# A change to a kernel

A Trainium2 kernel in raw Bass. Each change is traced through the code before it is run; then its result is given, and at the end why.

## The inputs

From the reference program:

~~~python
kernel_name = 'mk_prb_d1_jaxref_r8_7fc496'
~~~

The reference program's inputs, by name, type and shape:

~~~text
L0_attn_x: float32 [16, 256, 256]
L0_attn_Wq: float32 [256, 256]
L0_attn_Wkv: float32 [256, 64]
L0_attn_Wk: float32 [64, 256]
L0_attn_Wv: float32 [64, 256]
L0_attn_Wo: float32 [256, 256]
L0_ffn_gate_W_packed: int32 [2048, 128]
L0_ffn_gate_scales: float32 [2048, 8]
L0_ffn_up_W_packed: int32 [2048, 128]
L0_ffn_up_scales: float32 [2048, 8]
L0_ffn_down_W_packed: int32 [256, 1024]
L0_ffn_down_scales: float32 [256, 64]
~~~

## The kernel

This version passes the check below.

~~~python
import numpy as np
import concourse.bass as bass
import concourse.mybir as mybir
from concourse.alu_op_type import AluOpType as ALU
from contextlib import ExitStack
ACT = mybir.ActivationFunctionType
F32, F16, U16, I32 = mybir.dt.float32, mybir.dt.float16, mybir.dt.uint16, mybir.dt.int32
P = 128
B, S, D = 16, 256, 256
H, HD = 16, 16
L = 64
WINDOW, PERSIST = 128, 16
MLP, BLOCK = 2048, 32
TT = S // P
KT = D // P
STEPS = 16
CHUNKS = MLP // (2 * P)
IN_FLIGHT = 4
GROUPS = 4
EPS = 1e-5
UP = 256.0
DOWN = 1.0 / UP
MLP_UP = 64.0
MLP_DOWN = 1.0 / MLP_UP
MASKED = -1e30
GELU_CUBE = 0.044715
GELU_SLOPE = 0.7978845608028654
GATE, UPW, DOWNW = range(3)
def head_of(step):
    group, quadrant = divmod(step, 4)
    return 8 * (group // 2) + 2 * quadrant + group % 2
def some(count):
    return not isinstance(count, int) or count > 0
def layer(nc, x, wq, wkv, wk, wv, wo, packed, scales, out):
    ctx = ExitStack()
    with ctx:
        def sb(name, shape, dtype=F32):
            return ctx.enter_context(nc.sbuf_tensor(name, shape, dtype))
        def bank(name):
            return ctx.enter_context(nc.psum_tensor(name, [P, 512], F32))
        def sem(name):
            return ctx.enter_context(nc.semaphore(name))
        ident = sb("ident", [P, P])
        mask = sb("mask", [P, 3 * P])
        x_in = sb("x_in", [P, TT, D])
        x_res = sb("x_res", [P, TT, D])
        bn = sb("bn", [P, TT, 6])
        mv = sb("mv", [P, TT, 2])
        nm = sb("nm", [P, TT])
        ve = sb("ve", [P, TT])
        minus_half = sb("minus_half", [P, TT])
        rstd = sb("rstd", [P, TT])
        xn = sb("xn", [P, TT, D])
        xT_hi = sb("xT_hi", [P, 2, KT, S], F16)
        xT_lo = sb("xT_lo", [P, 2, KT, S], F16)
        A_WQ, A_WKV, A_WK, A_WV, A_WO, A_END = 0, 512, 768, 1024, 1280, 1792
        aw = sb("aw", [P, A_END])
        aw_hi = sb("aw_hi", [P, A_END], F16)
        aw_lo = sb("aw_lo", [P, A_END], F16)
        lat = sb("lat", [P, S], F16)
        q_pieces = sb("q_pieces", [P, 2, 2, S], F16)
        k_pieces = sb("k_pieces", [P, 2, 2, S], F16)
        q_stack = sb("q_stack", [P, 2, H // 4, 2 * S], F16)
        k_stack = sb("k_stack", [P, 2, H // 4, 2 * S], F16)
        v_pad = sb("v_pad", [P, 2, TT, H, 2 * HD])
        s_neg = sb("s_neg", [P, 2, 3 * P])
        nmax = sb("nmax", [P, 2, TT])
        probs = sb("probs", [P, 2, 3 * P])
        rowsum = sb("rowsum", [P, 2, TT])
        rrow = sb("rrow", [P, 2, TT])
        pT = sb("pT", [P, 8, 3 * P])
        o_hi = sb("o_hi", [P, 2, S], F16)
        o_lo = sb("o_lo", [P, 2, S], F16)
        sq = sb("sq", [P, 2, S])
        poly = sb("poly", [P, 2, S])
        th = sb("th", [P, 2, S])
        gelu = sb("gelu", [P, 2, S])
        inter = sb("inter", [P, 2, S])
        i_hi = sb("i_hi", [P, 4, S], F16)
        i_lo = sb("i_lo", [P, 4, S], F16)
        ffn = sb("ffn", [P, TT * D])
        o_sb = sb("o_sb", [P, TT * D])
        pk = sb("pk", [P, IN_FLIGHT, 3 * S], I32)
        sc = sb("sc", [P, IN_FLIGHT, 3 * S])
        code = sb("code", [P, 2, 3 * S], U16)
        sign = sb("sign", [P, 2, 2, 3 * S], U16)
        low = sb("low", [P, 2, 3 * S], F16)
        wf = sb("wf", [P, 2, 2, 3 * S])
        w_hi = sb("w_hi", [P, CHUNKS, 2, 3, S], F16)
        w_lo = sb("w_lo", [P, CHUNKS, 2, 3, S], F16)
        q_dram = nc.dram_tensor("q_rows", [2, P, 4, 2 * S], F16, kind="Internal").ap()
        k_dram = nc.dram_tensor("k_rows", [2, P, 4, 2 * S], F16, kind="Internal").ap()
        gu = [bank("gu0"), bank("gu1")]
        acc = bank("acc")
        sc_ps = bank("sc_ps")
        pT_ps = bank("pT_ps")
        o_ps = bank("o_ps")
        m0 = bank("m0")
        m1 = bank("m1")
        aw_loaded, aw_hi_done, aw_ready = [sem("aw_loaded0"), sem("aw_loaded1")], sem("aw_hi_done"), sem("aw_ready")
        pk_loaded = [sem(f"pk_loaded{c}") for c in range(CHUNKS)]
        decode = sem("decode")
        w_float = [sem(f"w_float{c}") for c in range(CHUNKS)]
        w_signed, w_hi_done, w_ready = sem("w_signed"), sem("w_hi_done"), sem("w_ready")
        const_step, const_ready = sem("const_step"), sem("const_ready")
        passed = sem("passed")
        x_loaded, res_loaded = sem("x_loaded"), sem("res_loaded")
        bn_done, aggr_done, stats_ready = sem("bn_done"), sem("aggr_done"), sem("stats_ready")
        rstd_done, xn_ready = sem("rstd_done"), sem("xn_ready")
        x_transposed, x_hi_done, x_split = sem("x_transposed"), sem("x_hi_done"), sem("x_split")
        lat_done, lat_hi_done, lat_split = sem("lat_done"), sem("lat_hi_done"), sem("lat_split")
        q_done, q_hi_done, q_split = sem("q_done"), sem("q_hi_done"), sem("q_split")
        k_done, k_hi_done, k_split = sem("k_done"), sem("k_hi_done"), sem("k_split")
        v_done, v_stored = sem("v_done"), sem("v_stored")
        q_rows_stored, k_rows_stored = sem("q_rows_stored"), sem("k_rows_stored")
        q_loaded, k_loaded = sem("q_loaded"), sem("k_loaded")
        scores_done, max_done, exp_done = sem("scores_done"), sem("max_done"), sem("exp_done")
        recip_done, normed = sem("recip_done"), sem("normed")
        pT_done, pT_stored, pv_done = sem("pT_done"), sem("pT_stored"), sem("pv_done")
        o_hi_done, o_split, wo_done = sem("o_hi_done"), sem("o_split"), sem("wo_done")
        gu_done, sq_done, poly_done = sem("gu_done"), sem("sq_done"), sem("poly_done")
        th_done, gelu_done, inter_done = sem("th_done"), sem("gelu_done"), sem("inter_done")
        i_hi_done, i_split, down_done = sem("i_hi_done"), sem("i_split"), sem("down_done")
        ffn_done, out_ready, out_stored = sem("ffn_done"), sem("out_ready"), sem("out_stored")
        def alone(eng):
            eng.sem_inc(passed, 1)
        x_tok = x.rearrange("b (t p) d -> b p t d", p=P)
        out_tok = out.rearrange("b (t p) d -> b p t d", p=P)
        Q_STORES, K_STORES = 1, 2
        block = ctx.enter_context(nc.Block())
        @block.sync
        def _(sp):
            def load_tokens(b):
                sp.dma_start(x_in[:, :, :], x_tok[b]).then_inc(x_loaded, 16)
            def store_rows(b, par):
                sp.wait_ge(q_split, b + 1)
                sp.dma_start(q_dram[par].rearrange("p (twice c) n -> p twice (c n)", twice=2),
                             q_pieces[:, :].rearrange("p (one c) t s -> p one (c t s)", one=1).to_broadcast([P, 2, 4 * S])).then_inc(q_rows_stored, 16)
                sp.wait_ge(k_split, b + 1)
                for first_row in range(2):
                    sp.dma_start(k_dram[par, :, first_row:4:2], k_pieces[:, :].rearrange("p c t s -> p c (t s)")).then_inc(k_rows_stored, 16)
            def load_stacks(b, par):
                sp.wait_ge(q_rows_stored, 16 * Q_STORES * (b + 1))
                sp.dma_start(q_stack[:, par, :, :], q_dram[par].rearrange("(g o d) c n -> (o d c) g n", o=2, d=HD)).then_inc(q_loaded, 16)
                sp.wait_ge(k_rows_stored, 16 * K_STORES * (b + 1))
                sp.dma_start(k_stack[:, par, :, :], k_dram[par].rearrange("(g o d) c n -> (o d c) g n", o=2, d=HD)).then_inc(k_loaded, 16)
            def batch(b, par, first, last):
                if not (first or last):
                    sp.wait_ge(xn_ready, TT * (b + 1))
                    alone(sp)
                    load_tokens(b + 1)
                if some(b):
                    sp.wait_ge(ffn_done, b)
                alone(sp)
                sp.dma_start(x_res[:, :, :], x_tok[b]).then_inc(res_loaded, 16)
                if not first:
                    if some(b):
                        sp.wait_ge(out_ready, b)
                    alone(sp)
                    sp.dma_start(out_tok[b - 1], o_sb[:, :].rearrange("p (t d) -> p t d", t=TT)).then_inc(out_stored, 16)
                if not last:
                    store_rows(b + 1, 1 - par)
                    if some(STEPS * b):
                        sp.wait_ge(scores_done, STEPS * b)
                    alone(sp)
                    load_stacks(b + 1, 1 - par)
            load_tokens(0)
            sp.dma_start(aw[:, A_WKV:A_WK].rearrange("p (t c n) -> p t c n", t=KT, c=2),
                         wkv.rearrange("(p t c) n -> p t c n", t=KT, c=1).to_broadcast([P, KT, 2, L])).then_inc(aw_loaded[0], 16)
            sp.dma_start(aw[:, A_WQ:A_WKV].rearrange("p (t n) -> p t n", t=KT),
                         wq.rearrange("(p t) n -> p t n", t=KT)).then_inc(aw_loaded[0], 16)
            def load_chunk(c):
                if c >= IN_FLIGHT:
                    sp.wait_ge(w_float[c - IN_FLIGHT], 1)
                sp.dma_start(pk[:, c % IN_FLIGHT, :], packed[:, c, :]).then_inc(pk_loaded[c], 16)
                sp.dma_start(sc[:, c % IN_FLIGHT, :],
                             scales[:, c:c + 1, :].to_broadcast([P // 16, 16, 3 * S])).then_inc(pk_loaded[c], 16)
            load_chunk(0)
            for c0, w in ((A_WK, wk), (A_WV, wv)):
                sp.dma_start(aw[:, c0:c0 + D], w.rearrange("(c l) n -> c l n", c=1).to_broadcast([2, L, D])).then_inc(aw_loaded[1], 16)
            sp.dma_start(aw[:, A_WO:A_END].rearrange("p (t n) -> p t n", t=2),
                         wo.rearrange("(t p) n -> p t n", t=2)).then_inc(aw_loaded[1], 16)
            load_chunk(1)
            store_rows(0, 0)
            load_stacks(0, 0)
            sp.wait_ge(xn_ready, TT)
            load_tokens(1)
            for c in range(2, CHUNKS):
                load_chunk(c)
            batch(0, 0, True, False)
            with sp.Fori(0, (B - 2) // 2) as it:
                batch(2 * it + 1, 1, False, False)
                batch(2 * it + 2, 0, False, False)
            batch(B - 1, 1, False, True)
            sp.wait_ge(out_ready, B)
            sp.dma_start(out_tok[B - 1], o_sb[:, :].rearrange("p (t d) -> p t d", t=TT)).then_inc(out_stored, 16)
            sp.wait_ge(out_stored, 16 * B)
        @block.gpsimd
        def _(pool):
            def scaled(c):
                pool.wait_ge(w_ready, c - 1)
                pool.wait_ge(w_signed, c + 1)
                nc.gpsimd.tensor_tensor(wf[:, c % 2], sign[:, c % 2].bitcast(F16),
                                        sc[:, c % IN_FLIGHT:c % IN_FLIGHT + 1, :].to_broadcast([P, 2, 3 * S]),
                                        ALU.mult).then_inc(w_float[c], 1)
            def weights_lo(c):
                pool.wait_ge(w_hi_done, c + 1)
                nc.gpsimd.tensor_tensor(w_lo[:, c].rearrange("p a m n -> p (a m n)"),
                                        wf[:, c % 2].rearrange("p a n -> p (a n)"),
                                        w_hi[:, c].rearrange("p a m n -> p (a m n)"), ALU.subtract).then_inc(w_ready, 1)
            def inverse_deviation(b):
                pool.wait_ge(stats_ready, 2 * (b + 1))
                nc.gpsimd.tensor_tensor(rstd[:, :], ve[:, :], minus_half[:, :], ALU.pow).then_inc(rstd_done, 1)
            def norm_tokens(b, t):
                pool.wait_ge(rstd_done, b + 1)
                if some(b):
                    pool.wait_ge(x_transposed, b)
                alone(pool)
                nc.gpsimd.tensor_scalar(xn[:, t, :], x_in[:, t, :], nm[:, t:t + 1], rstd[:, t:t + 1],
                                        ALU.add, ALU.mult).then_inc(xn_ready, 1)
            def intermediate_lo(n, i):
                pool.wait_ge(i_hi_done, n + 1)
                nc.gpsimd.tensor_tensor(i_lo[:, i % 4, :], inter[:, i % 2, :], i_hi[:, i % 4, :],
                                        ALU.subtract).then_inc(i_split, 1)
            def scale_probs(n, i):
                pool.wait_ge(recip_done, n + 1)
                alone(pool)
                r = i % 2
                nc.gpsimd.tensor_scalar(probs[:, r, 0:P], probs[:, r, 0:P], rrow[:, r, 0:1], 1.0, ALU.mult, ALU.mult)
                nc.gpsimd.tensor_scalar(probs[:, r, P:3 * P], probs[:, r, P:3 * P], rrow[:, r, 1:2], 1.0,
                                        ALU.mult, ALU.mult).then_inc(normed, 1)
            def batch(b, par, first, last):
                for i in range(STEPS):
                    n = STEPS * b + i
                    if not (first and i == 0):
                        intermediate_lo(n - 1, (i - 1) % STEPS)
                    if not first:
                        scale_probs(n, i)
                    if first and i % 2 == 1 and i // 2 + 2 < CHUNKS:
                        scaled(i // 2 + 2)
                    if i == 1 and not last:
                        inverse_deviation(b + 1)
                        norm_tokens(b + 1, 0)
                    if i == 2 and not last:
                        norm_tokens(b + 1, 1)
                    if first and i % 2 == 0 and i > 0 and i // 2 + 1 < CHUNKS:
                        weights_lo(i // 2 + 1)
            nc.gpsimd.memset(ident[:, :], 0.0).then_inc(const_step, 1)
            nc.gpsimd.memset(mask[:, :], 0.0).then_inc(const_step, 1)
            nc.gpsimd.memset(minus_half[:, :], -0.5).then_inc(const_step, 1)
            nc.gpsimd.memset(v_pad[:, :, :, :, :], 0.0).then_inc(const_ready, 1)
            pool.wait_ge(const_step, 3)
            nc.gpsimd.affine_select(out=ident[:, :], in_=ident[:, :], compare_op=ALU.not_equal, fill=1.0, base=0,
                                    pattern=[[-1, P]], channel_multiplier=1).then_inc(const_ready, 1)
            for c0 in (0, 2 * P):
                nc.gpsimd.affine_select(out=mask[:, c0:c0 + P], in_=mask[:, c0:c0 + P], compare_op=ALU.is_ge,
                                        fill=MASKED, base=0, pattern=[[-1, P]], channel_multiplier=1).then_inc(const_ready, 1)
            nc.gpsimd.affine_select(out=mask[:, P + PERSIST:2 * P], in_=mask[:, P + PERSIST:2 * P], compare_op=ALU.is_ge,
                                    fill=MASKED, base=PERSIST - (P - WINDOW) - 1, pattern=[[1, P - PERSIST]],
                                    channel_multiplier=-1).then_inc(const_ready, 1)
            inverse_deviation(0)
            norm_tokens(0, 0)
            norm_tokens(0, 1)
            weights_lo(0)
            weights_lo(1)
            batch(0, 0, True, False)
            with pool.Fori(0, (B - 2) // 2) as it:
                batch(2 * it + 1, 1, False, False)
                batch(2 * it + 2, 0, False, False)
            batch(B - 1, 1, False, True)
            intermediate_lo(STEPS * B - 1, STEPS - 1)
        @block.scalar
        def _(act):
            def hi_piece(dst, src, scale, done):
                nc.scalar.activation(dst, src, ACT.Copy, scale=scale).then_inc(done, 1)
            def weights_hi(c):
                act.wait_ge(w_float[c], 1)
                hi_piece(w_hi[:, c].rearrange("p a m n -> p (a m n)"), wf[:, c % 2].rearrange("p a n -> p (a n)"), 1.0, w_hi_done)
            def tokens_hi(b, par):
                act.wait_ge(x_transposed, b + 1)
                hi_piece(xT_hi[:, par], m0[:, :].rearrange("p (t s) -> p t s", t=KT), 1.0, x_hi_done)
            def latent_hi(b):
                if some(b):
                    act.wait_ge(v_done, b)
                act.wait_ge(lat_done, b + 1)
                hi_piece(lat[:, :], m0[:, 0:S], DOWN, lat_hi_done)
            def queries_hi(b):
                if some(b):
                    act.wait_ge(q_rows_stored, 16 * Q_STORES * b)
                act.wait_ge(q_done, b + 1)
                hi_piece(q_pieces[:, 0], m1[:, :].rearrange("p (t s) -> p t s", t=2), DOWN, q_hi_done)
            def keys_hi(b):
                if some(b):
                    act.wait_ge(k_rows_stored, 16 * K_STORES * b)
                act.wait_ge(k_done, b + 1)
                hi_piece(k_pieces[:, 0], m0[:, :].rearrange("p (t s) -> p t s", t=2), DOWN, k_hi_done)
            def values_store(b, par, t):
                act.wait_ge(v_done, b + 1)
                if some(GROUPS * (b - 1)):
                    act.wait_ge(pv_done, GROUPS * (b - 1))
                for odd in range(2):
                    dst = v_pad[:, par, t, odd:H:2, HD * odd:HD * odd + HD]
                    src = m1[:, D * t:D * t + D].rearrange("p (h d) -> p h d", d=HD)[:, odd:H:2, :]
                    hi_piece(dst, src, DOWN, v_stored)
            def attention_hi(b):
                if some(b):
                    act.wait_ge(wo_done, b)
                act.wait_ge(pv_done, GROUPS * (b + 1))
                hi_piece(o_hi[:, :, :], o_ps[:, :].rearrange("p (t s) -> p t s", t=2), 1.0, o_hi_done)
            def exponentials(n, i):
                if some(n - 1):
                    act.wait_ge(pT_done, n - 1)
                act.wait_ge(max_done, 2 * (n + 1))
                r = i % 2
                nc.scalar.activation(probs[:, r, 0:P], s_neg[:, r, 0:P], ACT.Exp, bias=nmax[:, r, 0:1], scale=-1.0,
                                     accum_out=rowsum[:, r, 0:1])
                nc.scalar.activation(probs[:, r, P:3 * P], s_neg[:, r, P:3 * P], ACT.Exp, bias=nmax[:, r, 1:2], scale=-1.0,
                                     accum_out=rowsum[:, r, 1:2]).then_inc(exp_done, 1)
            def scale_probs(n, i):
                act.wait_ge(recip_done, n + 1)
                r = i % 2
                nc.scalar.activation(probs[:, r, 0:P], probs[:, r, 0:P], ACT.Copy, scale=rrow[:, r, 0:1])
                nc.scalar.activation(probs[:, r, P:3 * P], probs[:, r, P:3 * P], ACT.Copy,
                                     scale=rrow[:, r, 1:2]).then_inc(normed, 1)
            def squares(n, i):
                act.wait_ge(gu_done, n + 1)
                nc.scalar.activation(sq[:, i % 2, :], gu[i % 2][:, 0:S], ACT.Square,
                                     scale=GELU_CUBE ** 0.5 * MLP_DOWN).then_inc(sq_done, 1)
            def tanhs(n, i):
                act.wait_ge(poly_done, n + 1)
                nc.scalar.activation(th[:, i % 2, :], poly[:, i % 2, :], ACT.Tanh, scale=GELU_SLOPE * MLP_DOWN).then_inc(th_done, 1)
            def intermediate_hi(n, i):
                if some(n - 3):
                    act.wait_ge(down_done, n - 3)
                act.wait_ge(inter_done, n + 1)
                hi_piece(i_hi[:, i % 4, :], inter[:, i % 2, :], 1.0, i_hi_done)
            def store_pT(b, i):
                n = STEPS * b + i
                if i % 4 == 0:
                    if some(GROUPS * b + i // 4 - 1):
                        act.wait_ge(pv_done, GROUPS * b + i // 4 - 1)
                act.wait_ge(pT_done, n + 1)
                nc.scalar.activation(pT[:, i % 8, :], pT_ps[:, 0:3 * P], ACT.Copy).then_inc(pT_stored, 1)
            def batch(b, par, first, last):
                for i in range(STEPS):
                    n = STEPS * b + i
                    exponentials(n, i)
                    squares(n, i)
                    if not (first and i == 0):
                        if i == 0:
                            store_pT(b - 1, STEPS - 1)
                        else:
                            store_pT(b, i - 1)
                    if i == 2 and not first:
                        attention_hi(b - 1)
                    if not last:
                        if i == 3:
                            tokens_hi(b + 1, 1 - par)
                        if i == 6:
                            latent_hi(b + 1)
                        if i == 8:
                            queries_hi(b + 1)
                        if i == 10:
                            keys_hi(b + 1)
                        if i in (11, 12):
                            values_store(b + 1, 1 - par, i - 11)
                    if first and i > 0:
                        intermediate_hi(n - 1, i - 1)
                    if first:
                        scale_probs(n, i)
                    tanhs(n, i)
                    if first and i % 2 == 0 and i > 0 and i // 2 + 1 < CHUNKS:
                        weights_hi(i // 2 + 1)
            def weights_of_attention(part, loads, c0, c1):
                act.wait_ge(aw_loaded[part], 16 * loads)
                hi_piece(aw_hi[:, c0:c1], aw[:, c0:c1], UP, aw_hi_done)
            weights_of_attention(0, 2, 0, A_WK)
            act.wait_ge(const_ready, 5)
            tokens_hi(0, 0)
            weights_of_attention(1, 3, A_WK, A_END)
            latent_hi(0)
            queries_hi(0)
            keys_hi(0)
            weights_hi(0)
            values_store(0, 0, 0)
            values_store(0, 0, 1)
            weights_hi(1)
            batch(0, 0, True, False)
            with act.Fori(0, (B - 2) // 2) as it:
                batch(2 * it + 1, 1, False, False)
                batch(2 * it + 2, 0, False, False)
            batch(B - 1, 1, False, True)
            store_pT(B - 1, STEPS - 1)
            attention_hi(B - 1)
        @block.vector
        def _(dve):
            code_all = code[:, :, :].rearrange("p a n -> p (a n)")
            low_all = low[:, :, :].rearrange("p a n -> p (a n)")
            DECODE_STEPS = 5
            def sign_all(c):
                return sign[:, c % 2].rearrange("p a n -> p (a n)")
            def extract(c):
                dve.wait_ge(pk_loaded[c], 16 * 2)
                byte = pk[:, c % IN_FLIGHT, :].bitcast(U16).rearrange("p (n two) -> p n two", two=2)[:, :, 0]
                for nibble, shift in ((0, 9), (1, 5)):
                    op = nc.vector.tensor_scalar(code[:, nibble, :], byte, shift, 0x1E00, ALU.logical_shift_left, ALU.bitwise_and)
                op.then_inc(decode, 1)
            def signs(c):
                if c >= 2:
                    dve.wait_ge(w_float[c - 2], 1)
                dve.wait_ge(decode, DECODE_STEPS * c + 1)
                nc.vector.tensor_scalar(sign_all(c), code_all, 0x1000, 3, ALU.bitwise_and, ALU.logical_shift_left).then_inc(decode, 1)
            def magnitudes(c):
                dve.wait_ge(decode, DECODE_STEPS * c + 2)
                nc.vector.tensor_scalar(code_all, code_all, 0x0E00, 0x5000, ALU.bitwise_and, ALU.bitwise_or).then_inc(decode, 1)
            def corrections(c):
                dve.wait_ge(decode, DECODE_STEPS * c + 3)
                nc.vector.tensor_scalar(low_all, code_all.bitcast(F16), -64.0, 0.0, ALU.add, ALU.min).then_inc(decode, 1)
            def corrected(c):
                dve.wait_ge(decode, DECODE_STEPS * c + 4)
                nc.vector.tensor_tensor(low_all, low_all, code_all.bitcast(F16), ALU.add).then_inc(decode, 1)
            def signed(c):
                dve.wait_ge(decode, DECODE_STEPS * c + 5)
                nc.vector.tensor_tensor(sign_all(c), sign_all(c), low_all.bitcast(U16), ALU.bitwise_xor).then_inc(w_signed, 1)
            def scaled(c):
                if some(c - 1):
                    dve.wait_ge(w_ready, c - 1)
                dve.wait_ge(w_signed, c + 1)
                nc.vector.scalar_tensor_tensor(out=wf[:, c % 2], in0=sign[:, c % 2].bitcast(F16), scalar=1.0,
                                               in1=sc[:, c % IN_FLIGHT:c % IN_FLIGHT + 1, :].to_broadcast([P, 2, 3 * S]),
                                               op0=ALU.mult, op1=ALU.mult).then_inc(w_float[c], 1)
            def lo_piece(dst, src, hi, scale, done):
                nc.vector.scalar_tensor_tensor(out=dst, in0=src, scalar=scale, in1=hi,
                                               op0=ALU.mult, op1=ALU.subtract).then_inc(done, 1)
            def stats(b):
                dve.wait_ge(x_loaded, 16 * (b + 1))
                for t in range(TT):
                    op = nc.vector.bn_stats(bn[:, t, :], x_in[:, t, :])
                op.then_inc(bn_done, 1)
            def moments(b):
                dve.wait_ge(bn_done, b + 1)
                alone(dve)
                for t in range(TT):
                    op = nc.vector.bn_aggr(mv[:, t, :], bn[:, t, :])
                op.then_inc(aggr_done, 1)
                dve.wait_ge(aggr_done, b + 1)
                nc.vector.tensor_scalar(nm[:, :], mv[:, :, 0], -1.0, None, ALU.mult).then_inc(stats_ready, 1)
                nc.vector.tensor_scalar(ve[:, :], mv[:, :, 1], EPS, None, ALU.add).then_inc(stats_ready, 1)
            def tokens_lo(b, par):
                dve.wait_ge(x_hi_done, b + 1)
                lo_piece(xT_lo[:, par], m0[:, :].rearrange("p (t s) -> p t s", t=KT), xT_hi[:, par], 1.0, x_split)
            def latent_lo(b):
                dve.wait_ge(lat_hi_done, b + 1)
                lo_piece(lat[L:P, :], m0[L:P, 0:S], lat[L:P, :], DOWN, lat_split)
            def queries_lo(b):
                dve.wait_ge(q_hi_done, b + 1)
                lo_piece(q_pieces[:, 1], m1[:, :].rearrange("p (t s) -> p t s", t=2), q_pieces[:, 0], DOWN, q_split)
            def keys_lo(b):
                dve.wait_ge(k_hi_done, b + 1)
                lo_piece(k_pieces[:, 1], m0[:, :].rearrange("p (t s) -> p t s", t=2), k_pieces[:, 0], DOWN, k_split)
            def attention_lo(b):
                dve.wait_ge(o_hi_done, b + 1)
                lo_piece(o_lo[:, :, :], o_ps[:, :].rearrange("p (t s) -> p t s", t=2), o_hi[:, :, :], 1.0, o_split)
            def add_ffn(b):
                dve.wait_ge(down_done, STEPS * (b + 1))
                dve.wait_ge(res_loaded, 16 * (b + 1))
                nc.vector.scalar_tensor_tensor(out=ffn[:, :], in0=acc[:, :], scalar=MLP_DOWN,
                                               in1=x_res[:, :, :].rearrange("p t d -> p (t d)"),
                                               op0=ALU.mult, op1=ALU.add).then_inc(ffn_done, 1)
            def add_attention(b):
                if some(16 * b):
                    dve.wait_ge(out_stored, 16 * b)
                dve.wait_ge(wo_done, b + 1)
                dve.wait_ge(ffn_done, b + 1)
                nc.vector.scalar_tensor_tensor(out=o_sb[:, :], in0=m1[:, :], scalar=DOWN, in1=ffn[:, :],
                                               op0=ALU.mult, op1=ALU.add).then_inc(out_ready, 1)
            def maxima(n, i):
                if some(n - 1):
                    dve.wait_ge(exp_done, n - 1)
                dve.wait_ge(scores_done, n + 1)
                alone(dve)
                r = i % 2
                for t, (c0, c1) in enumerate(((0, P), (P, 3 * P))):
                    nc.vector.tensor_tensor_reduce(out=s_neg[:, r, c0:c1], in0=sc_ps[:, c0:c1], in1=mask[:, c0:c1],
                                                   scale=-1.0 / HD ** 0.5, scalar=3e38, op0=ALU.add, op1=ALU.min,
                                                   accum_out=nmax[:, r, t:t + 1]).then_inc(max_done, 1)
            def reciprocals(n, i):
                dve.wait_ge(exp_done, n + 1)
                nc.vector.reciprocal(rrow[:, i % 2, :], rowsum[:, i % 2, :]).then_inc(recip_done, 1)
            def polynomial(n, i):
                dve.wait_ge(sq_done, n + 1)
                nc.vector.scalar_tensor_tensor(out=poly[:, i % 2, :], in0=sq[:, i % 2, :], scalar=1.0,
                                               in1=gu[i % 2][:, 0:S], op0=ALU.add, op1=ALU.mult).then_inc(poly_done, 1)
            def twice_gelu(n, i):
                dve.wait_ge(th_done, n + 1)
                nc.vector.scalar_tensor_tensor(out=gelu[:, i % 2, :], in0=th[:, i % 2, :], scalar=1.0,
                                               in1=gu[i % 2][:, 0:S], op0=ALU.add, op1=ALU.mult).then_inc(gelu_done, 1)
            def gated(n, i):
                if some(n - 1):
                    dve.wait_ge(i_split, n - 1)
                dve.wait_ge(gelu_done, n + 1)
                nc.vector.scalar_tensor_tensor(out=inter[:, i % 2, :], in0=gelu[:, i % 2, :], scalar=0.5 * MLP_DOWN * MLP_DOWN,
                                               in1=gu[i % 2][:, S:2 * S], op0=ALU.mult, op1=ALU.mult).then_inc(inter_done, 1)
            def intermediate_hi(n, i):
                if some(n - 3):
                    dve.wait_ge(down_done, n - 3)
                dve.wait_ge(inter_done, n + 1)
                nc.vector.tensor_copy(i_hi[:, i % 4, :], inter[:, i % 2, :]).then_inc(i_hi_done, 1)
            def batch(b, par, first, last):
                for i in range(STEPS):
                    n = STEPS * b + i
                    before = (i - 1) % STEPS
                    c = i // 2 + 2
                    begins = first and i % 2 == 0 and c < CHUNKS
                    ends = first and i % 2 == 1 and c < CHUNKS
                    if i == 2 and not first:
                        add_ffn(b - 1)
                    maxima(n, i)
                    if begins:
                        extract(c)
                    if not (first and i == 0):
                        twice_gelu(n - 1, before)
                    if begins:
                        signs(c)
                    if ends:
                        corrected(c)
                    if i == 3 and not first:
                        attention_lo(b - 1)
                    if i == 5 and not first:
                        add_attention(b - 1)
                    if not last:
                        if i == 0:
                            stats(b + 1)
                        if i == 1:
                            moments(b + 1)
                        if i == 4:
                            tokens_lo(b + 1, 1 - par)
                        if i == 7:
                            latent_lo(b + 1)
                        if i == 9:
                            queries_lo(b + 1)
                        if i == 11:
                            keys_lo(b + 1)
                    if not (first and i == 0):
                        gated(n - 1, before)
                    reciprocals(n, i)
                    if begins:
                        magnitudes(c)
                    if ends:
                        signed(c)
                    if not first:
                        intermediate_hi(n - 1, before)
                    polynomial(n, i)
                    if begins:
                        corrections(c)
                if first:
                    dve.wait_ge(i_hi_done, STEPS - 1)
            stats(0)
            moments(0)
            def weights_of_attention(part, c0, c1):
                dve.wait_ge(aw_hi_done, part + 1)
                lo_piece(aw_lo[:, c0:c1], aw[:, c0:c1], aw_hi[:, c0:c1], UP, aw_ready)
            weights_of_attention(0, 0, A_WK)
            extract(0)
            signs(0)
            magnitudes(0)
            dve.wait_ge(const_ready, 5)
            tokens_lo(0, 0)
            weights_of_attention(1, A_WK, A_END)
            corrections(0)
            corrected(0)
            latent_lo(0)
            signed(0)
            scaled(0)
            queries_lo(0)
            keys_lo(0)
            extract(1)
            signs(1)
            magnitudes(1)
            corrections(1)
            corrected(1)
            signed(1)
            scaled(1)
            batch(0, 0, True, False)
            with dve.Fori(0, (B - 2) // 2) as it:
                batch(2 * it + 1, 1, False, False)
                batch(2 * it + 2, 0, False, False)
            batch(B - 1, 1, False, True)
            end, at = STEPS * B - 1, STEPS - 1
            twice_gelu(end, at)
            gated(end, at)
            intermediate_hi(end, at)
            attention_lo(B - 1)
            add_ffn(B - 1)
            add_attention(B - 1)
        @block.tensor
        def _(pe):
            def product(out_, terms, begin=True, end=True, loose=False):
                for j, (w, m) in enumerate(terms):
                    op = nc.tensor.matmul(out_, w, m, start=begin and j == 0, stop=end and j == len(terms) - 1,
                                          skip_group_check=loose)
                return op
            def pieces(w, m):
                (wh, wl), (mh, ml) = w, m
                return [(wh, mh), (wh, ml), (wl, mh)]
            def xT(par, t):
                return xT_hi[:, par, t, :], xT_lo[:, par, t, :]
            def aws(c0, c1):
                return aw_hi[:, c0:c1], aw_lo[:, c0:c1]
            def transpose_tokens(b):
                pe.wait_ge(xn_ready, TT * (b + 1))
                if some(b):
                    pe.wait_ge(k_split, b)
                for t in range(KT):
                    for tt in range(TT):
                        op = nc.tensor.transpose(m0[:, S * t + P * tt:S * t + P * tt + P], xn[:, tt, t:D:KT], ident[:, :])
                op.then_inc(x_transposed, 1)
            def latent(b, par):
                pe.wait_ge(x_split, b + 1)
                product(m0[:, 0:S], [p for t in range(KT) for p in
                                     pieces(aws(A_WKV + P * t, A_WKV + P * t + P), xT(par, t))]).then_inc(lat_done, 1)
            def queries(b, par, tile):
                if tile == 0:
                    if some(b - 1):
                        pe.wait_ge(out_ready, b - 1)
                op = product(m1[:, S * tile:S * tile + S],
                             [p for t in range(KT) for p in
                              pieces(aws(A_WQ + D * t + P * tile, A_WQ + D * t + P * tile + P), xT(par, t))])
                if tile == 1:
                    op.then_inc(q_done, 1)
            def keys(b):
                pe.wait_ge(lat_split, b + 1)
                for tile in range(2):
                    c0 = A_WK + P * tile
                    op = product(m0[:, S * tile:S * tile + S], [(w, lat[:, :]) for w in aws(c0, c0 + P)])
                op.then_inc(k_done, 1)
            def values(b):
                pe.wait_ge(q_split, b + 1)
                for tt in range(TT):
                    op = product(m1[:, D * tt:D * tt + D], [(lat[:, P * tt:P * tt + P], w) for w in aws(A_WV, A_WO)])
                op.then_inc(v_done, 1)
            def scores(b, par, i):
                n = STEPS * b + i
                if i == 0:
                    pe.wait_ge(q_loaded, 16 * (b + 1))
                    pe.wait_ge(k_loaded, 16 * (b + 1))
                if some(2 * n):
                    pe.wait_ge(max_done, 2 * n)
                t, g, o = head_of(i) // 8, head_of(i) % 8 // 2, head_of(i) % 2
                rows, cols = slice(64 * o, 64 * o + 64), slice(S * t, S * t + S)
                q, k = q_stack[rows, par, g, cols], k_stack[rows, par, g, cols]
                product(sc_ps[:, 0:P], [(q[:, 0:P], k[:, 0:P])])
                product(sc_ps[:, P:3 * P], [(q[:, P:S], k[:, 0:S])]).then_inc(scores_done, 1)
            def gate_up(b, par, i, first):
                n = STEPS * b + i
                if i == 0:
                    pe.wait_ge(x_split, b + 1)
                if first:
                    pe.wait_ge(w_ready, i // 2 + 1)
                if some(n - 1):
                    pe.wait_ge(inter_done, n - 1)
                cols = slice(P * (i % 2), P * (i % 2) + P)
                for m in (GATE, UPW):
                    op = product(gu[i % 2][:, S * m:S * m + S],
                                 [p for t in range(KT) for p in
                                  pieces((w_hi[:, i // 2, t, m, cols], w_lo[:, i // 2, t, m, cols]), xT(par, t))])
                op.then_inc(gu_done, 1)
            def transpose_probs(n, i):
                pe.wait_ge(normed, n + 1)
                if some(n):
                    pe.wait_ge(pT_stored, n)
                for c in range(3):
                    op = nc.tensor.transpose(pT_ps[:, P * c:P * c + P], probs[:, i % 2, P * c:P * c + P], ident[:, :])
                op.then_inc(pT_done, 1)
            def down(b, i):
                n = STEPS * b + i
                if i == 0:
                    if some(b):
                        pe.wait_ge(ffn_done, b)
                pe.wait_ge(i_split, n + 1)
                w = w_hi[:, i // 2, i % 2, DOWNW, :], w_lo[:, i // 2, i % 2, DOWNW, :]
                for tt in range(TT):
                    hidden = i_hi[:, i % 4, P * tt:P * tt + P], i_lo[:, i % 4, P * tt:P * tt + P]
                    op = product(acc[:, D * tt:D * tt + D], pieces(hidden, w), begin=i == 0 and tt == 0,
                                 end=i == STEPS - 1, loose=True)
                op.then_inc(down_done, 1)
            def attend(b, par, g):
                pe.wait_ge(pT_stored, STEPS * b + 4 * g + 4)
                if g == 0:
                    pe.wait_ge(v_stored, 4 * (b + 1))
                    if some(b):
                        pe.wait_ge(o_split, b)
                tile, odd = divmod(g, 2)
                for kt, (c0, c1, first_token) in enumerate(((0, S, 0), (S, 3 * P, P))):
                    for quadrant in range(4):
                        i = 4 * g + quadrant
                        r = 32 * quadrant
                        op = nc.tensor.matmul(o_ps[r:r + 32, S * tile + first_token:S * tile + S],
                                              v_pad[:, par, kt, head_of(i), :], pT[:, i % 8, c0:c1],
                                              start=odd == 0 and kt == 0, stop=odd == 1 and kt == 1, skip_group_check=True)
                op.then_inc(pv_done, 1)
            def project(b, batches):
                pe.wait_ge(o_split, b + 1)
                pe.wait_ge(v_stored, 4 * batches)
                for tt in range(TT):
                    tokens = slice(P * tt, P * tt + P)
                    op = product(m1[:, D * tt:D * tt + D],
                                 [p for t in range(2) for p in
                                  pieces((o_hi[:, t, tokens], o_lo[:, t, tokens]), aws(A_WO + D * t, A_WO + D * t + D))])
                op.then_inc(wo_done, 1)
            def batch(b, par, first, last):
                for i in range(STEPS):
                    n = STEPS * b + i
                    scores(b, par, i)
                    gate_up(b, par, i, first)
                    if i >= 2:
                        down(b, i - 2)
                    elif not first:
                        down(b - 1, STEPS - 2 + i)
                    if not (first and i == 0):
                        transpose_probs(n - 1, (i - 1) % STEPS)
                    if i == 1 and not first:
                        attend(b - 1, 1 - par, GROUPS - 1)
                    if i in (5, 9, 13):
                        attend(b, par, i // 4 - 1)
                    if i == 4 and not first:
                        project(b - 1, b + 1)
                    if not last:
                        if i == 3:
                            transpose_tokens(b + 1)
                        if i == 6:
                            latent(b + 1, 1 - par)
                        if i in (7, 8):
                            queries(b + 1, 1 - par, i - 7)
                        if i == 10:
                            keys(b + 1)
                        if i == 11:
                            values(b + 1)
            pe.wait_ge(const_ready, 5)
            transpose_tokens(0)
            pe.wait_ge(aw_ready, 1)
            latent(0, 0)
            queries(0, 0, 0)
            queries(0, 0, 1)
            pe.wait_ge(aw_ready, 2)
            keys(0)
            values(0)
            batch(0, 0, True, False)
            with pe.Fori(0, (B - 2) // 2) as it:
                batch(2 * it + 1, 1, False, False)
                batch(2 * it + 2, 0, False, False)
            batch(B - 1, 1, False, True)
            transpose_probs(STEPS * B - 1, STEPS - 1)
            down(B - 1, STEPS - 2)
            attend(B - 1, 1, GROUPS - 1)
            down(B - 1, STEPS - 1)
            project(B - 1, B)
def kernel(**inputs):
    import numpy as _np
    import concourse.bacc as _bacc
    from concourse.bass_utils import run_bass_kernel_spmd as _run
    a = {k.removeprefix("L0_"): _np.asarray(v) for k, v in inputs.items()}
    def by_byte(w):
        return w.reshape(CHUNKS, P, 2, -1).transpose(3, 0, 2, 1).reshape(-1, CHUNKS, 2 * P)
    def by_unit(w):
        return w.T.reshape(CHUNKS, -1, D).transpose(1, 0, 2)
    packed = _np.stack([by_byte(a["ffn_gate_W_packed"]), by_byte(a["ffn_up_W_packed"]), by_unit(a["ffn_down_W_packed"])], axis=2)
    scales = _np.stack([by_byte(a["ffn_gate_scales"]), by_byte(a["ffn_up_scales"]), by_unit(a["ffn_down_scales"])], axis=2)
    arrays = {
        "x": a["attn_x"], "wq": a["attn_Wq"], "wkv": a["attn_Wkv"], "wk": a["attn_Wk"], "wv": a["attn_Wv"], "wo": a["attn_Wo"],
        "packed": packed.reshape(P, CHUNKS, 3 * S), "scales": scales.reshape(P // 16, CHUNKS, 3 * S),
    }
    arrays = {k: _np.ascontiguousarray(v) for k, v in arrays.items()}
    nc = _bacc.Bacc("TRN2", target_bir_lowering=False, num_devices=1)
    aps = [nc.dram_tensor(k, v.shape, mybir.dt.from_np(v.dtype), kind="ExternalInput").ap() for k, v in arrays.items()]
    out = nc.dram_tensor("out", (B, S, D), F32, kind="ExternalOutput").ap()
    layer(nc, *aps, out)
    return _run(nc, [arrays], core_ids=[0]).results[0]["out"]
~~~

## The check

Each version is built for the chip and then run in the instruction-level simulator with its race detector on. The run must end, and the outputs must be finite and agree with the reference within bounds. A version can fail by a data race, a semaphore race, a deadlock, NaN or inf, wrong values, a read of memory that it has not written, or a refusal by the build. The simulator fills memory that was never written with NaN and refuses most reads of bytes that still belong to an earlier tile.

## Change 1, to the kernel above

~~~diff
--- before.py
+++ after.py
@@ -113,7 +113,7 @@
         k_done, k_hi_done, k_split = sem("k_done"), sem("k_hi_done"), sem("k_split")
         v_done, v_stored = sem("v_done"), sem("v_stored")
         q_rows_stored, k_rows_stored = sem("q_rows_stored"), sem("k_rows_stored")
-        q_loaded, k_loaded = sem("q_loaded"), sem("k_loaded")
+        q_loaded, k_loaded, rest_loaded = sem("q_loaded"), sem("k_loaded"), sem("rest_loaded")
         scores_done, max_done, exp_done = sem("scores_done"), sem("max_done"), sem("exp_done")
         recip_done, normed = sem("recip_done"), sem("normed")
         pT_done, pT_stored, pv_done = sem("pT_done"), sem("pT_stored"), sem("pv_done")
@@ -139,6 +139,8 @@
                 sp.wait_ge(k_split, b + 1)
                 for first_row in range(2):
                     sp.dma_start(k_dram[par, :, first_row:4:2], k_pieces[:, :].rearrange("p c t s -> p c (t s)")).then_inc(k_rows_stored, 16)
+            def stack_rows(dram, par):
+                return dram[par].rearrange("(g o d) c n -> o (d c) g n", o=2, d=HD)
             def load_stacks(b, par):
                 sp.wait_ge(q_rows_stored, 16 * Q_STORES * (b + 1))
                 sp.dma_start(q_stack[:, par, :, :], q_dram[par].rearrange("(g o d) c n -> (o d c) g n", o=2, d=HD)).then_inc(q_loaded, 16)
@@ -182,7 +184,12 @@
                          wo.rearrange("(t p) n -> p t n", t=2)).then_inc(aw_loaded[1], 16)
             load_chunk(1)
             store_rows(0, 0)
-            load_stacks(0, 0)
+            for rows, q_sem, k_sem in ((slice(0, P // 2), q_loaded, k_loaded), (slice(P // 2, P), rest_loaded, rest_loaded)):
+                half = rows.start // (P // 2)
+                sp.wait_ge(q_rows_stored, 16 * Q_STORES)
+                sp.dma_start(q_stack[rows, 0, :, :], stack_rows(q_dram, 0)[half]).then_inc(q_sem, 16)
+                sp.wait_ge(k_rows_stored, 16 * K_STORES)
+                sp.dma_start(k_stack[rows, 0, :, :], stack_rows(k_dram, 0)[half]).then_inc(k_sem, 16)
             sp.wait_ge(xn_ready, TT)
             load_tokens(1)
             for c in range(2, CHUNKS):
@@ -236,8 +243,8 @@
                         intermediate_lo(n - 1, (i - 1) % STEPS)
                     if not first:
                         scale_probs(n, i)
-                    if first and i % 2 == 1 and i // 2 + 2 < CHUNKS:
-                        scaled(i // 2 + 2)
+                    if first and i % 2 == 1 and i // 2 + 3 < CHUNKS:
+                        scaled(i // 2 + 3)
                     if i == 1 and not last:
                         inverse_deviation(b + 1)
                         norm_tokens(b + 1, 0)
@@ -262,6 +269,7 @@
             norm_tokens(0, 0)
             norm_tokens(0, 1)
             weights_lo(0)
+            scaled(2)
             weights_lo(1)
             batch(0, 0, True, False)
             with pool.Fori(0, (B - 2) // 2) as it:
@@ -369,8 +377,8 @@
                     if first:
                         scale_probs(n, i)
                     tanhs(n, i)
-                    if first and i % 2 == 0 and i > 0 and i // 2 + 1 < CHUNKS:
-                        weights_hi(i // 2 + 1)
+                    if first and i % 2 == 1 and i // 2 + 2 < CHUNKS:
+                        weights_hi(i // 2 + 2)
             def weights_of_attention(part, loads, c0, c1):
                 act.wait_ge(aw_loaded[part], 16 * loads)
                 hi_piece(aw_hi[:, c0:c1], aw[:, c0:c1], UP, aw_hi_done)
@@ -510,7 +518,7 @@
                 for i in range(STEPS):
                     n = STEPS * b + i
                     before = (i - 1) % STEPS
-                    c = i // 2 + 2
+                    c = i // 2 + 3
                     begins = first and i % 2 == 0 and c < CHUNKS
                     ends = first and i % 2 == 1 and c < CHUNKS
                     if i == 2 and not first:
@@ -571,9 +579,9 @@
             corrected(0)
             latent_lo(0)
             signed(0)
-            scaled(0)
             queries_lo(0)
             keys_lo(0)
+            scaled(0)
             extract(1)
             signs(1)
             magnitudes(1)
@@ -581,6 +589,12 @@
             corrected(1)
             signed(1)
             scaled(1)
+            extract(2)
+            signs(2)
+            magnitudes(2)
+            corrections(2)
+            corrected(2)
+            signed(2)
             batch(0, 0, True, False)
             with dve.Fori(0, (B - 2) // 2) as it:
                 batch(2 * it + 1, 1, False, False)
@@ -639,11 +653,13 @@
                 for tt in range(TT):
                     op = product(m1[:, D * tt:D * tt + D], [(lat[:, P * tt:P * tt + P], w) for w in aws(A_WV, A_WO)])
                 op.then_inc(v_done, 1)
-            def scores(b, par, i):
+            def scores(b, par, i, first):
                 n = STEPS * b + i
                 if i == 0:
                     pe.wait_ge(q_loaded, 16 * (b + 1))
                     pe.wait_ge(k_loaded, 16 * (b + 1))
+                if i == 4 and first:
+                    pe.wait_ge(rest_loaded, 16 * 2)
                 if some(2 * n):
                     pe.wait_ge(max_done, 2 * n)
                 t, g, o = head_of(i) // 8, head_of(i) % 8 // 2, head_of(i) % 2
@@ -711,7 +727,7 @@
             def batch(b, par, first, last):
                 for i in range(STEPS):
                     n = STEPS * b + i
-                    scores(b, par, i)
+                    scores(b, par, i, first)
                     gate_up(b, par, i, first)
                     if i >= 2:
                         down(b, i - 2)
~~~

### Trace

1. The hunks in order.
- A new semaphore `rest_loaded`.
- A helper `stack_rows`: views `q_dram`/`k_dram` as `o (d c) g n`.
- SP prologue: `load_stacks(0, 0)` becomes four DMAs into rows 0:64 and 64:128 of `q_stack`/`k_stack`, parity 0.
- Pool: `scaled(i // 2 + 3)` at odd i of batch 0, and `scaled(2)` between `weights_lo(0)` and `weights_lo(1)`; touches `wf`, `sign`, `sc`, `w_float`.
- ACT: `weights_hi(i // 2 + 2)` at odd i instead of even i.
- DVE: `c = i // 2 + 3` in the loop, chunk 2 decoded in the prologue, `scaled(0)` moved behind `keys_lo(0)`.
- PE: `scores` takes `first` and waits `rest_loaded` 32 at i = 4.

2. Does the half view give the same rows? `dram[par]` is [128, 4, 512]; with o=2, d=16, g=4. The old form put (o, d, c) at partition 64o+4d+c. The new form gives [2, 64, 4, 512], where (d c) merges because d strides 4·512 and c strides 512. Index `[half]` selects o, and `q_stack[rows, 0, :, :]` is [64, 4, 512]. Rows 0:64 get o=0 and rows 64:128 get o=1. Values and shapes match, and dim 0 carries the partitions.

3. Which score steps read rows 64:128? `head_of(step)` adds `group % 2`, so o = (i//4) % 2: i 0..3 give 0, 4..7 give 1, 8..11 give 0, 12..15 give 1. First use of the upper rows is i=4, where `if i == 4 and first: pe.wait_ge(rest_loaded, 16 * 2)` stands ahead of both products. Two DMAs add 16 each, so 32 needs both whole. The Trainium skill's DMA page warns that a shared semaphore can pass an intermediate value early; 32 is the full sum and no third DMA uses it, so the warning does not bite.

4. Do `q_loaded` and `k_loaded` keep their counts? The lower half adds 16 to each, later `load_stacks` add 16 per batch, and the wait is 16(b+1). Could batch 1's DMA meet batch 0's wait? `load_stacks(1, 1)` follows `store_rows(1, 1)`, which waits `q_split` 2. That needs PE's `queries(1)` at i=7,8, after PE passed the wait at i=0. Ordered.

5. Can parity-0 rows or `q_dram[0]` be overwritten while the upper half is still in flight? The stack reload is in SP `batch(1)`, after `scores_done` 16, behind PE's `rest_loaded` wait at n=4. The DRAM rewrite `store_rows(2, 0)` needs `q_split` 3, later than the same wait. Reads of DRAM follow `q_rows_stored` 16 and `k_rows_stored` 32.

6. DVE prologue. `scaled(0)` waits only `w_signed` 1, set by `signed(0)`. ACT runs `keys_hi(0)` before `weights_hi(0)`, so `keys_lo(0)` does not depend on `w_float[0]`. No cycle. `scaled(0)` still precedes `extract(1)`, so its `w_signed` wait still separates `signed(0)`'s read of `low` from `corrections(1)`.

7. Chunk 2 on DVE. `extract(2)` needs `pk_loaded[2]` 32. SP reaches `load_chunk(2)` after `q_split` 1, `k_split` 1, the row stores and `xn_ready` 2; DVE issued `queries_lo(0)` and `keys_lo(0)` earlier, so the splits arrive. `code` was last read by `corrected(1)`, and `signed(1)` waited decode 10. `signs(2)` waits `w_float[0]` and decode 11, then writes `sign[0]`, whose reader `scaled(0)` has finished. `corrections(2)` writes `low` after `scaled(1)` waited `w_signed` 2. Decode ends at 15.

8. Pool prologue: `scaled(2)` waits `w_ready` 1 and `w_signed` 3. It writes `wf[0]`; both readers, `weights_hi(0)` and `weights_lo(0)`, are finished at `w_ready` 1, because the latter waited `w_hi_done` 1. `weights_lo(1)` behind it needs `w_hi_done` 2, from `weights_hi(1)`, which needs `w_float[1]` from DVE `scaled(1)`, ahead of `extract(2)`. Nothing in DVE's chunk 2 needs `weights_lo(1)`. No circle.

9. Loop coverage, CHUNKS = 8. DVE begins c=3 at i=0 up to c=7 at i=8; ends at i=1..9. Pool `scaled`: 3 at i=1, 5 at i=5, 7 at i=9. ACT `weights_hi`: 2 at i=1, 7 at i=11. Pool `weights_lo`: 2 at i=2, 7 at i=12. Each chunk 0..7 appears once at each stage, in order, so counted `w_hi_done`, `w_ready`, `w_signed` still mean chunk c.

10. `wf` and `sign` slots. `scaled(3)` waits `w_ready` 2 (lo 1, prologue); `scaled(4)` at i=3 waits 3 (lo 2 at i=2); `scaled(7)` at i=9 waits 6 (lo 5 at i=8). Each clears the earlier readers of its `wf` slot. `signs(4)` at i=2 waits `w_float[2]`, `signs(5)` at i=4 waits `w_float[3]`, `signs(7)` at i=8 waits `w_float[5]` (Pool i=5). All come from earlier iterations.

11. `low` between `signed(2)` and `corrections(3)`: DVE runs no `w_signed` wait there. However, `corrections(3)` closes i=0, after `reciprocals(0)` waited `exp_done` 1, which ACT raises only after `max_done` from `maxima(0)`, queued behind `signed(2)`. The skill's PSUM page calls the VectorE queue strict FIFO, so `max_done` from `maxima(0)` covers `signed(2)`'s read of `low`. For c=7, `signed(6)` at i=7 and `corrections(7)` at i=8 have the same chain. Closed.

12. Input slots: `load_chunk(6)` overwrites `pk[2]`, `sc[2]` after `w_float[2]`, and `load_chunk(7)` waits `w_float[3]`, from Pool at i=1. Could SP, blocked there, starve i ≤ 1? `stats(1)` at i=0 needs `x_loaded` 32, and `load_tokens(1)` is issued before the chunks. The rest-half loads also precede them. `extract(4)` at i=2 needs only `w_float[0]`.

13. Cross-engine circle at i=1. Pool `scaled(3)` needs `w_signed` 4 from DVE `signed(3)`, after `gated(0)` and `reciprocals(1)`; those need `th_done` 1 and `exp_done` 2. ACT's i=1 reaches `exponentials(1)` first, then `store_pT(0, 0)`, which needs `normed` 1 raised by ACT at i=0. `weights_hi(2)` needs `w_float[2]`, already on its way from the Pool prologue. ACT at i=3 `weights_hi(3)` needs Pool i=1. `gate_up` at i=4 needs `w_ready` 3, Pool i=2, with `weights_hi(2)` at ACT i=1. ACT at i=11 needs `w_float[7]`, Pool i=9. Progress is always from earlier or equal steps.

14. Legality: no new operand shape on compute engines; Pool touches SBUF only. One semaphore is added to well under the 256 on the core, of which some are reserved. `scores` has one caller and it passes `first`.

15. Nothing found stands. The riskiest new access is the score product at i=4 reading rows 64:128, closed by `pe.wait_ge(rest_loaded, 16 * 2)`; the next is `scaled(2)` writing `wf[0]`, closed by `pool.wait_ge(w_ready, c - 1)`. The forecast is a run that ends with correct values; the residual doubt is the same-queue reuse of `low`.

Verdict before the run: it passes the check (chance of passing: 90 in 100).

### Result

The version passed the check.

## Why change 1 passed

A near version failed with a semaphore race:

~~~text
SemaphoreRace: PE (I-3143) waits for semaphore $150 q_loaded >= 16, which can be met by SP (I-68) (incremented it to 16) and also by SP (I-72) (incremented it to 32): on hardware the wait may pass after either.
~~~

From that version to this one (the hunks that bear on the fault; 5 others are left out):

~~~diff
--- before.py
+++ after.py
@@ -114,5 +114,5 @@
         v_done, v_stored = sem("v_done"), sem("v_stored")
         q_rows_stored, k_rows_stored = sem("q_rows_stored"), sem("k_rows_stored")
-        q_loaded, k_loaded = sem("q_loaded"), sem("k_loaded")
+        q_loaded, k_loaded, rest_loaded = sem("q_loaded"), sem("k_loaded"), sem("rest_loaded")
         scores_done, max_done, exp_done = sem("scores_done"), sem("max_done"), sem("exp_done")
         recip_done, normed = sem("recip_done"), sem("normed")
@@ -185,9 +185,10 @@
             load_chunk(1)
             store_rows(0, 0)
-            for rows in (slice(0, P // 2), slice(P // 2, P)):
+            for rows, q_sem, k_sem in ((slice(0, P // 2), q_loaded, k_loaded), (slice(P // 2, P), rest_loaded, rest_loaded)):
+                half = rows.start // (P // 2)
                 sp.wait_ge(q_rows_stored, 16 * Q_STORES)
-                sp.dma_start(q_stack[rows, 0, :, :], stack_rows(q_dram, 0)[rows.start // (P // 2)]).then_inc(q_loaded, 16)
+                sp.dma_start(q_stack[rows, 0, :, :], stack_rows(q_dram, 0)[half]).then_inc(q_sem, 16)
                 sp.wait_ge(k_rows_stored, 16 * K_STORES)
-                sp.dma_start(k_stack[rows, 0, :, :], stack_rows(k_dram, 0)[rows.start // (P // 2)]).then_inc(k_loaded, 16)
+                sp.dma_start(k_stack[rows, 0, :, :], stack_rows(k_dram, 0)[half]).then_inc(k_sem, 16)
             sp.wait_ge(xn_ready, TT)
             load_tokens(1)
@@ -648,8 +656,9 @@
             def scores(b, par, i, first):
                 n = STEPS * b + i
-                if i == 0 or i == 4 and first:
-                    loads = b + 2 if not first else i // 4 + 1
-                    pe.wait_ge(q_loaded, 16 * loads)
-                    pe.wait_ge(k_loaded, 16 * loads)
+                if i == 0:
+                    pe.wait_ge(q_loaded, 16 * (b + 1))
+                    pe.wait_ge(k_loaded, 16 * (b + 1))
+                if i == 4 and first:
+                    pe.wait_ge(rest_loaded, 16 * 2)
                 if some(2 * n):
                     pe.wait_ge(max_done, 2 * n)
~~~

The riskiest place is the split first stack load. `q_stack` and `k_stack` now arrive as two halves, and PE starts step 0 on rows 0:64 while rows 64:128 may still be in flight.

In the near version both halves incremented `q_loaded` and `k_loaded`. The message shows it: the wait `q_loaded >= 16` could be met by SP (I-68), which raised it to 16, or by SP (I-72), which raised it to 32. Nothing orders the two completions. The skill's DMA page states the rule: completions of one issuing engine are not FIFO, and when two DMAs in flight share a semaphore, engines of the later one can fill the earlier one's count.

Here the tuples `(slice(0, P // 2), q_loaded, k_loaded)` and `(slice(P // 2, P), rest_loaded, rest_loaded)` separate them. `q_loaded` and `k_loaded` each get 16 per batch, so the wait is `16 * (b + 1)` again. `rest_loaded` is awaited only at its full 32, before step 4, the first with o = 1. Batch 1's loads cannot meet batch 0's wait: they follow `q_split` 2, which needs PE past step 0.

That the moved weight decoding had no part in the message is likely; it names only `q_loaded`.

The trace in hindsight. Steps 3 and 4 decided it: the full count of 32 on `rest_loaded`, and one increment of 16 per batch on `q_loaded` and `k_loaded`.

One slip, in step 10: "All come from earlier iterations". `signs(4)` waits `w_float[2]`, which Pool raises in `scaled(2)` before the loop; only `w_float[3]` and `w_float[5]` come from earlier iterations, i = 1 and i = 5. The conclusion is unaffected.

The pass settles the doubt kept in step 15 for the simulator: reuse of `low` between `signed(2)` and `corrections(3)` raises no race there. On a chip it is not run. Step 14's semaphore total was not added up.

To carry over. When one load is split so that its consumer can start on the first part, check that no wait below the full count shares a semaphore with a part whose increment is ordered neither after that wait nor after the increments it counts. Check also that the wait for the rest stands before the first step that reads those rows.
